# A change to a kernel

A Trainium2 kernel in raw Bass. Each change is traced through the code before it is run; then its result is given, and at the end why.

## The inputs

From the reference program:

~~~python
kernel_name = 'mk_macaron_d1_jaxref_r4_edfe48'
_drawn_inputs = setup_inputs
def setup_inputs(seed: int=0):
    np.random.seed(seed)
    _w = jnp.asarray
    def _L0_attn_setup():
        import jax, jax.numpy as jnp
        import numpy as np
        B, T, D = (2, 512, 256)
        H = 16
        HD = D // H
        WINDOW = 128
        N_GLOBAL = 1
        SCALE = 1.0 / np.sqrt(HD)
        def _attend_mask(T):
            idx = jnp.arange(T)
            dist = jnp.abs(idx[:, None] - idx[None, :])
            attend = dist <= WINDOW
            glb = idx < N_GLOBAL
            attend = attend | glb[:, None] | glb[None, :]
            return attend
        key = jax.random.key(seed)
        ks = jax.random.split(key, 5)
        scale_w = 1.0 / np.sqrt(D)
        return {'x': jax.random.normal(ks[0], (B, T, D), dtype=jnp.float32), 'Wq': jax.random.normal(ks[1], (D, D), dtype=jnp.float32) * scale_w, 'Wk': jax.random.normal(ks[2], (D, D), dtype=jnp.float32) * scale_w, 'Wv': jax.random.normal(ks[3], (D, D), dtype=jnp.float32) * scale_w, 'Wo': jax.random.normal(ks[4], (D, D), dtype=jnp.float32) * scale_w}
    _L0_attn_in = _L0_attn_setup()
    def _L0_ffn_setup():
        import jax, jax.numpy as jnp
        import numpy as np
        CAPACITY_FACTOR = 1.25
        key = jax.random.key(seed)
        ks = jax.random.split(key, 6)
        B, S, H, E = (4, 1024, 256, 8)
        scale = 1.0 / np.sqrt(H)
        return {'tokens': jax.random.normal(ks[0], (B, S, H), dtype=jnp.float32), 'gate_w': jax.random.normal(ks[1], (E, H), dtype=jnp.float32) * scale, 'w1': jax.random.normal(ks[2], (E, H, H), dtype=jnp.float32) * scale, 'b1': jax.random.normal(ks[3], (E, H), dtype=jnp.float32) * 0.01, 'w2': jax.random.normal(ks[4], (E, H, H), dtype=jnp.float32) * scale, 'b2': jax.random.normal(ks[5], (E, H), dtype=jnp.float32) * 0.01}
    _L0_ffn_in = _L0_ffn_setup()
    _d = {'L0_attn_x': _L0_attn_in['x'], 'L0_attn_Wq': _L0_attn_in['Wq'], 'L0_attn_Wk': _L0_attn_in['Wk'], 'L0_attn_Wv': _L0_attn_in['Wv'], 'L0_attn_Wo': _L0_attn_in['Wo'], 'L0_ffn_gate_w': _L0_ffn_in['gate_w'], 'L0_ffn_w1': _L0_ffn_in['w1'], 'L0_ffn_b1': _L0_ffn_in['b1'], 'L0_ffn_w2': _L0_ffn_in['w2'], 'L0_ffn_b2': _L0_ffn_in['b2']}
    _x0 = _d['L0_attn_x']
    _d['L0_attn_x'] = jax.random.normal(jax.random.fold_in(jax.random.key(seed), 1), (4, 2048, 256), dtype=_x0.dtype)
    del _x0
    return _d
def setup_inputs(seed=0):
    import zlib
    import numpy as np
    out = dict(_drawn_inputs(seed))
    spreads = {}
    factors = {}
    for name, (base, spread) in spreads.items():
        noise = np.random.default_rng([zlib.crc32(name.encode()), seed]).standard_normal(out[name].shape)
        drawn = base * np.exp(spread * noise) if base else spread * noise
        out[name] = jnp.asarray(drawn.astype(out[name].dtype))
    for name, factor in factors.items():
        out[name] = (out[name] * factor).astype(out[name].dtype)
    return out
~~~

## The kernel

This version passes the check below. Parts that the changes do not touch are left out, as marked.

~~~python
import concourse.bass as bass
from concourse import mybir
from contextlib import ExitStack
FP32 = mybir.dt.float32
BF16 = mybir.dt.bfloat16
I32 = mybir.dt.int32
ALU = mybir.AluOpType
ACT = mybir.ActivationFunctionType
AX = mybir.AxisListType
B, T, D = 4, 2048, 256
H, HD = 16, 16
E = 8
N = B * T
# ... lines 14 to 16 left out
WINDOW = 128
P = 128
NT = T // P
KC = D // P
HG = 4
NG = H // HG
# ... lines 23 to 31 stand in the diff
C_PICK = C_BAND + 3 * WIN
C_DIAG = C_PICK + NG * SP
C_RANK = C_DIAG + H * VW
C_END = C_RANK + E
def build(nc, x, wqk, wback, wv, wo, gate, w1, b1, w2, b2, consts, x1, out):
    ctx = ExitStack()
    with ctx:
        def sb(name, shape, dt=FP32):
            return ctx.enter_context(nc.sbuf_tensor(name, shape, dt))
        q_stack = [sb(f"q_stack{i}", [P, HG, T], BF16) for i in range(2)]
        k_stack = [sb(f"k_stack{i}", [P, HG, T + 2 * WINDOW], BF16) for i in range(2)]
        xnT = sb("xnT", [P, KC, T])
        v_sb = sb("v_sb", [P, NT, H * VW + SP - VW])
# ... lines 45 to 51 stand in the diff
        wv_sb = sb("wv_sb", [P, KC, D])
        wo_sb = sb("wo_sb", [P, KC, D])
        gate_sb = sb("gate_sb", [P, KC, SP])
        con = sb("con", [P, C_END])
        ones = sb("ones", [P, P])
        neg_half = sb("neg_half", [P, 4])
        v0_all = sb("v0_all", [P, H * VW])
        o_raw = sb("o_raw", [P, 4 * P])
        o_add = sb("o_add", [P, 4, HG, VW])
# ... lines 61 to 71 stand in the diff
        var_eps = sb("var_eps", [P, NT])
        rstd = sb("rstd", [P, NT])
        small = sb("small", [P, 64])
        junk = sb("junk", [P, 2, WIN], BF16)
        o0_norm = sb("o0_norm", [1, H, HD])
# ... lines 77 to 82 stand in the diff
        sg_arg = probs_flat[:, 3584:3840].rearrange("p (m h) -> p m h", h=H)
        masked_o0 = probs_flat[:, 3840:3840 + H * VW]
        o0_row = probs_flat[0:1, 4112:4112 + H * VW]
        pgT = probs_flat[:, 4400:4400 + NT * SP].rearrange("p (m c) -> p m c", c=SP)
        uw = probs_flat[:, 4912:4912 + KC * SP].rearrange("p (k c) -> p k c", k=KC)
        first_scaled = probs_flat[:, 4976:4976 + NG * SP].rearrange("p (g c) -> p g c", g=NG)
        wts = rest[:, 0, :].rearrange("p (t e) -> p t e", e=E)
        ident = con[:, C_IDENT:C_IDENT + P]
        band = [con[:, C_BAND + i * WIN:C_BAND + (i + 1) * WIN] for i in range(3)]
        pick = con[:, C_PICK:C_PICK + NG * SP].rearrange("p (g c) -> p g c", g=NG)
# ... lines 93 to 95 left out
        bank = [ctx.enter_context(nc.psum_tensor(f"bank{i}", [P, 512], FP32)) for i in range(2)]
        s_banks = ctx.enter_context(nc.psum_tensor("s_banks", [P, 4, 512], FP32))
        o_bank = ctx.enter_context(nc.psum_tensor("o_bank", [P, 512], FP32))
        misc = ctx.enter_context(nc.psum_tensor("misc", [P, 512], FP32))
        names = ["x_in0", "x_in1", "x_in2", "x_in3", "consts_in", "filled", "stats_ready", "moments_ready",
                 "eps_added", "rstd_ready", "xn_ready", "xnT_psum", "xnT_ready", "v_psum", "v_ready",
# ... lines 102 to 108 stand in the diff
                 "attn_ready"]
        sems = {n: ctx.enter_context(nc.semaphore(n)) for n in names}
        nums = [s.num for s in sems.values()]
        assert max(nums) - min(nums) + 1 == len(nums)
        S = sems
        def reset():
            nc.all_engine_barrier(sems_to_clear=range(min(nums), max(nums) + 1))
        with nc.Block() as block:
            @block.sync
            def _(sp):
                for dst, src in ((con[:, :], consts), (wqk_sb[:, :, :, :], wqk), (wback_sb[:, :, :], wback),
                                 (wv_sb[:, :, :], wv), (wo_sb[:, :, :], wo), (gate_sb[:, :, 0:E], gate)):
                    sp.dma_start(dst, src).then_inc(S["consts_in"], 16)
                sp.wait_ge(S["consts_in"], 6 * 16)
# ... lines 123 to 128 left out
        def norm_block(ntiles, load=None, gate_to=None, values=False, project=False, store=None):
            chunks = ntiles // 4
            pairs = ntiles // 2
            with nc.Block() as block:
                @block.sync
                def _(sp):
                    if load:
                        load(sp)
                    if store:
                        for c in range(chunks):
                            sp.wait_ge(S["x2_ready"], 2 * c + 2)
                            sp.dma_start(store(c), x_b[:, 4 * c:4 * c + 4, :]).then_inc(S["stored"], 16)
                        sp.wait_ge(S["stored"], 16 * chunks)
                @block.vector
                def _(dve):
                    if project:
                        dve.tensor_copy(attn[0:1, 0, :], o0_norm[0:1, :, :].rearrange("p h c -> p (h c)"))\
                           .then_inc(S["dve_step"], 1)
                    def normalise(c):
# ... lines 148 to 150 left out
                        for t in range(4 * c, 4 * c + 4):
                            dve.tensor_scalar(xn[:, t % 8, :], x_b[:, t, :], mean_var[:, t, 0:1],
                                              rstd[:, t:t + 1], ALU.subtract, ALU.mult)\
                               .then_inc(S["xn_ready"], 1)
                    def take_values(u):
                        dve.wait_ge(S["v_psum"], u + 1)
                        dve.tensor_copy(v_heads[:, 2 * u, :, 0:HD],
                                        s_banks[:, u % 2, 0:D].rearrange("p (h c) -> p h c", c=HD))
                        dve.tensor_copy(v_heads[:, 2 * u + 1, :, 0:HD],
                                        s_banks[:, u % 2, D:2 * D].rearrange("p (h c) -> p h c", c=HD))\
# ... lines 161 to 166 stand in the diff
                                    x_b[:, 2 * u:2 * u + 2, :],
                                    s_banks[:, 2 + u % 2, :].rearrange("p (t d) -> p t d", t=2),
                                    x_b[:, 2 * u:2 * u + 2, :], ALU.add).then_inc(S["x2_ready"], 1)
                            dve.wait_ge(S["x2_ready"], 2 * c + 2)
                        else:
                            dve.wait_ge(S[f"x_in{c}"], 16)
                        if c:
                            dve.wait_ge(S["moments_ready"], 4 * c)
                        for t in range(4 * c, 4 * c + 4):
                            dve.bn_stats(stats[:, t % 4, :], x_b[:, t, :]).then_inc(S["stats_ready"], 1)
# ... lines 177 to 189 left out
                    if gate_to is not None:
                        dve.wait_ge(S["gate_cols"], 1)
                        if ntiles == NT:
                            dve.tensor_copy(
                                gate_to().rearrange("p (g c) e -> p g c e", g=4),
# ... lines 195 to 206 left out
                def _(act):
                    def take_attnT(u):
# ... lines 209 to 211 left out
                        act.activation(attnT[:, u % 2, :, :],
                                       s_banks[:, u % 2, :].rearrange("p (k n) -> p k n", k=KC),
                                       ACT.Copy).then_inc(S["proj_in_sbuf"], 1)
                    def take_xnT(u):
                        act.wait_ge(S["xnT_psum"], u + 1)
                        act.activation(xnT[:, :, 2 * P * u:2 * P * (u + 1)],
                                       bank[u % 2][:, :].rearrange("p (k n) -> p k n", k=KC),
                                       ACT.Copy).then_inc(S["xnT_ready"], 1)
                    for c in range(chunks + 2):
                        if project and c < chunks:
# ... lines 222 to 226 left out
                    if gate_to is not None:
                        act.wait_ge(S["gate_psum"], 1)
                        act.activation(strip_rows, misc[:, :], ACT.Copy).then_inc(S["gate_rows"], 1)
                @block.tensor
                def _(pe):
                    def project_pair(u):
# ... lines 233 to 236 left out
                        for k in range(KC):
                            for i in range(2):
                                last = pe.transpose(s_banks[:, u % 2, k * 2 * P + i * P:k * 2 * P + (i + 1) * P],
                                                    attn[:, 2 * u + i, k * P:(k + 1) * P], ident)
# ... lines 241 to 251 left out
                    def transpose_pair(u):
# ... lines 253 to 255 left out
                        for k in range(KC):
                            for i in range(2):
                                last = pe.transpose(bank[u % 2][:, k * 2 * P + i * P:k * 2 * P + (i + 1) * P],
                                                    xn[:, (2 * u + i) % 8, k * P:(k + 1) * P], ident)
# ... lines 260 to 270 left out
                    for c in range(chunks + 2):
                        if project and c < chunks:
# ... lines 273 to 283 left out
                    if gate_to is not None:
                        pe.wait_ge(S["xnT_ready"], pairs)
                        for k in range(KC):
                            for g in range(4):
                                last = pe.matmul(misc[SP * g:SP * (g + 1), :], gate_sb[:, k, :],
# ... lines 289 to 292 left out
                        if project:
                            pe.wait_ge(S["x2_ready"], pairs)
                        for c in range(4):
                            last = pe.transpose(s_banks[:, 3, P * c:P * (c + 1)],
                                                strip_rows[:, P * c:P * (c + 1)], ident)
                        last.then_inc(S["gate_cols"], 1)
            reset()
        def load_batch(dram, b):
            def load(sp):
                for c in range(NT // 4):
                    sp.dma_start(x_b[:, 4 * c:4 * c + 4, :],
                                 dram[bass.ds(b, 1), 512 * c:512 * (c + 1), :]
                                 .rearrange("o (t p) d -> p (o t) d", p=P)).then_inc(S[f"x_in{c}"], 16)
            return load
        def route():
            L = B * NT
# ... lines 309 to 315 left out
            with nc.Block() as block:
                @block.vector
                def _(dve):
                    done = [0]
                    def step(ins):
                        done[0] += 1
                        ins.then_inc(S["dve_step"], 1)
# ... lines 323 to 351 left out
                def _(act):
                    act.wait_ge(S["dve_step"], 2)
                    act.activation(tmp[1], tmp[0], ACT.Exp).then_inc(S["act_step"], 1)
# ... lines 355 to 361 left out
        def experts(src, dst):
# ... lines 363 to 372 left out
            with nc.Fori(0, N // 512) as c:
                norm_block(4, load=lambda sp: sp.dma_start(x_b[:, 0:4, :], chunk_of(src, c))
                           .then_inc(S["x_in0"], 16))
                with nc.Fori(0, E) as e:
                    kept = nc.values_load(flags[0:1, bass.ds(e, 1)], min_val=0, max_val=1)
                    with nc.If(kept != 0):
                        with nc.Block() as block:
                            @block.sync
                            def _(sp):
                                for to, frm in ((w1_sb, w1[bass.ds(e, 1)].rearrange("o p k n -> p (o k) n")),
                                                (w2_sb, w2[bass.ds(e, 1)].rearrange("o p k n -> p (o k) n")),
                                                (b1_sb, b1[bass.ds(e, 1)].rearrange("o p k -> p (o k)")),
                                                (b2_sb, b2[bass.ds(e, 1), :])):
                                    sp.dma_start(to, frm).then_inc(S["consts_in"], 16)
# ... lines 387 to 410 left out
                            def _(dve):
                                dve.tensor_copy(weight, wts[:, bass.ds(c * 4, 4), bass.ds(e, 1)]
                                                .rearrange("p t o -> p (t o)")).then_inc(S["dve_step"], 1)
                                dve.wait_ge(S["dve_step"], 1)
                                for t in range(4):
                                    dve.wait_ge(S["pe_step"], KC + t + 1)
                                    dve.scalar_tensor_tensor(out=x_b[:, t, :], in0=s_banks[:, t, 0:D],
                                                             scalar=weight[:, t:t + 1], in1=x_b[:, t, :],
                                                             op0=ALU.mult, op1=ALU.add)
                        reset()
                with nc.Block() as block:
                    @block.sync
                    def _(sp):
                        sp.dma_start(chunk_of(dst, c), x_b[:, 0:4, :]).then_inc(S["stored"], 16)
                        sp.wait_ge(S["stored"], 16)
                reset()
        def first_token_block():
            with nc.Block() as block:
                @block.tensor
                def _(pe):
                    for g in range(NG):
# ... lines 432 to 438 left out
                    pe.wait_ge(S["dve_step"], NG)
                    for k in range(KC):
                        for g in range(NG):
                            last = pe.matmul(bank[1][:, k * SP:(k + 1) * SP], wback_sb[:, g, k * P:(k + 1) * P],
                                             first_scaled[:, g, :], start=(g == 0), stop=(g == NG - 1))
                    last.then_inc(S["pe_step"], 1)
                    pe.wait_ge(S["dve_step"], NG + 1)
                    for k in range(KC):
                        for g in range(4):
                            last = pe.matmul(misc[SP * g:SP * (g + 1), :], uw[:, k, :],
# ... lines 449 to 452 left out
                    for c in range(4):
                        last = pe.transpose(s_banks[:, 0, P * c:P * (c + 1)],
                                            strip_rows[:, P * c:P * (c + 1)], ident)
                    last.then_inc(S["pe_step"], 1)
                    pe.wait_ge(S["dve_step"], NG + 2)
                    pe.transpose(bank[0][0:1, 128:256], small[:, 0:1], ident).then_inc(S["pe_step"], 1)
                    pe.wait_ge(S["dve_step"], NG + 4)
# ... lines 460 to 463 left out
                    for m in range(NT):
# ... lines 465 to 469 left out
                    pe.wait_ge(S["dve_step"], NG + 7)
# ... lines 471 to 473 left out
                def _(act):
                    act.wait_ge(S["pe_step"], 4)
                    act.activation(strip_rows, misc[:, :], ACT.Copy).then_inc(S["act_step"], 1)
                    act.wait_ge(S["dve_step"], NG + 6)
                    act.activation(pgT[:, :, 0:H], sg_arg, ACT.Exp, scale=LOGIT_SCALE)\
                       .then_inc(S["act_step"], 1)
                @block.gpsimd
                def _(pool):
                    pool.memset(v_heads[:, :, :, HD], 1.0).then_inc(S["filled"], 1)
# ... lines 483 to 485 left out
                def _(dve):
                    dve.wait_ge(S["pe_step"], 1)
                    for g in range(NG):
# ... lines 489 to 497 left out
                    cols = s_banks[:, 0, :].rearrange("p (c g e) -> p c g e", c=4, g=4)
                    dve.tensor_copy(s0T[:, :, :].rearrange("p (g c) h -> p g c h", g=4),
                                    cols.rearrange("p c g e -> p g c e")[:, :, :, H:2 * H])\
# ... lines 501 to 508 left out
                    dve.wait_ge(S["dve_step"], NG + 5)
                    dve.tensor_tensor(sg_arg,
                                      s_banks[:, 0, :].rearrange("p (m e) -> p m e", m=NT)[:, :, 0:H],
                                      small[:, 8:8 + H].unsqueeze(1).to_broadcast([P, NT, H]),
                                      ALU.subtract).then_inc(S["dve_step"], 1)
# ... lines 514 to 519 left out
                       .then_inc(S["dve_step"], 1)
                    dve.wait_ge(S["dve_step"], NG + 8)
                    heads = o0_row.rearrange("p (h c) -> p h c", c=VW)
                    dve.reciprocal(small[0:1, 48:48 + H], heads[:, :, HD]).then_inc(S["dve_step"], 1)
                    dve.wait_ge(S["dve_step"], NG + 9)
                    dve.tensor_tensor(o0_norm[0:1, :, :], heads[:, :, 0:HD],
# ... lines 526 to 534 stand in the diff
        def events(k):
            if k < A_STEPS:
                yield "A", k
# ... lines 538 to 545 stand in the diff
                yield "PV", k - LAG_PV
            if 0 <= k - LAG_OUT < A_STEPS and (k - LAG_OUT) % 4 == 3:
# ... lines 548 to 555 stand in the diff
            return 16 * STACK_DMAS * (g // 2 + 1)
        def band_block():
            with nc.Block() as block:
# ... lines 559 to 596 stand in the diff
                    def misc_bank():
                        if used[0]:
                            pe.wait_ge(S["misc_free"], used[0])
                        used[0] += 1
                    def qk(g, c):
                        misc_bank()
                        for k in range(KC):
                            last = pe.matmul(misc[:, :], wqk_sb[:, g, k, :], xnT[:, k, 512 * c:512 * (c + 1)],
                                             start=(k == 0), stop=(k == KC - 1))
                        last.then_inc(S["misc_full"], 1)
# ... lines 607 to 609 left out
                    for k in range(STEPS):
                        for kind, n in events(k):
                            if kind == "A":
                                g, t = divmod(n, NT)
                                if t == 0 or t == 7:
                                    pe.wait_ge(stack_sem(g, int(t == 7)), stacked(g))
                                for h in range(HG):
                                    i = HG * n + h
                                    if i >= 2:
                                        pe.wait_ge(S["a_free"], i - 1)
                                    for s in range(4):
                                        q = P * t + SP * s
                                        last = pe.matmul(bank[i % 2][SP * s:SP * (s + 1), 0:WIN],
                                                         q_stack[g % 2][0:KROWS, h, q:q + SP],
                                                         k_stack[g % 2][0:KROWS, h, q:q + WIN],
                                                         start=True, stop=True)
                                    last.then_inc(S["a_full"], 1)
# ... lines 627 to 643 stand in the diff
                                        pe.wait_ge(S["exp_ready"], i - 1)
                                    for h in (2 * hp, 2 * hp + 1):
                                        last = pe.matmul(s_banks[:, 2 * (i % 2) + h % 2, c0:c1],
                                                         k_stack[g % 2][:, h, WINDOW + P * j:WINDOW + P * (j + 1)],
                                                         q_stack[g % 2][:, h, P * (j - 1) + c0:P * (j - 1) + c1],
                                                         start=True, stop=True)
                                    last.then_inc(S["b_full"], 1)
                            elif kind == "PV":
                                g, i = divmod(n, NT)
                                pe.wait_ge(S["band_ready"], band_count(min(n + 1, NT * g + NT - 1)))
                                if n % 4 == 0 and n:
                                    pe.wait_ge(S["o_copied"], n // 4)
                                keys = [j for j in (i - 1, i, i + 1) if 0 <= j < NT]
                                for j in keys:
                                    for h in range(HG):
                                        head = HG * g + h
# ... lines 660 to 665 left out
                            elif kind == "OUT":
                                pe.wait_ge(S["o_copied"], n + 1)
                                misc_bank()
                                for i in range(4):
                                    last = pe.transpose(misc[:, P * i:P * (i + 1)], o_raw[:, P * i:P * (i + 1)],
                                                        ident)
                                last.then_inc(S["misc_full"], 1)
                @block.scalar
                def _(act):
                    used = [0]
                    def piece1(g, c):
                        used[0] += 1
# ... lines 678 to 684 stand in the diff
                    for k in range(STEPS):
                        for kind, n in events(k):
                            if kind == "QK":
# ... lines 688 to 696 stand in the diff
                                c0, c1 = window(j)
                                if n >= 4:
                                    act.wait_ge(S["pv_done"], n - 2)
                                for hp in range(2):
                                    i = 2 * n + hp
                                    act.wait_ge(S["b_full"], i + 1)
                                    act.activation(probs[:, j % 4, 2 * hp:2 * hp + 2, c0:c1],
                                                   s_banks[:, 2 * (i % 2):2 * (i % 2) + 2, c0:c1],
                                                   ACT.Exp, scale=LOGIT_SCALE).then_inc(S["exp_ready"], 1)
                            elif kind == "PV" and n % 4 == 3:
                                act.wait_ge(S["pv_done"], n + 1)
                                if n >= 4:
                                    act.wait_ge(S["misc_full"], used[0])
                                act.activation(o_raw[:, :], o_bank[:, :], ACT.Copy).then_inc(S["o_copied"], 1)
                            elif kind == "OUT":
                                used[0] += 1
                @block.gpsimd
                def _(pool):
                    for s in range(2):
                        pool.memset(q_stack[s][KROWS:P, :, :], 0.0).then_inc(S["pool_step"], 1)
                        pool.memset(k_stack[s][KROWS:P, :, :], 0.0).then_inc(S["pool_step"], 1)
                        pool.memset(k_stack[s][0:KROWS, :, 0:WINDOW], 0.0).then_inc(S["pool_step"], 1)
                        pool.memset(k_stack[s][0:KROWS, :, WINDOW + T:], 0.0).then_inc(S["pool_step"], 1)
                    pool.wait_ge(S["pool_step"], 8)
                    pool.memset(k_stack[0][KROWS:KROWS + 3, :, :], 1.0).then_inc(S["pool_step"], 1)
                    pool.memset(k_stack[1][KROWS:KROWS + 3, :, :], 1.0).then_inc(S["pool_step"], 1)
                    pool.wait_ge(S["pool_step"], 10)
                    pool.sem_inc(S["filled"], 1)
                    def piece3(g, c):
                        n = 4 * g + c
# ... lines 727 to 735 stand in the diff
                        for kind, n in events(k):
                            if kind == "QK":
                                piece3(*n)
                            elif kind == "B":
                                g, j = divmod(n, NT)
                                pool.wait_ge(S["exp_ready"], 2 * n + 2)
                                if j > 0:
                                    part = probs[:, j % 4, :, 0:P]
                                    pool.affine_select(out=part, in_=part, compare_op=ALU.is_ge, fill=0.0,
                                                       base=0, pattern=[[0, HG], [1, P]],
                                                       channel_multiplier=-1).then_inc(S["band_ready"], 1)
                                if j < NT - 1:
                                    part = probs[:, j % 4, :, 2 * P:3 * P]
                                    pool.affine_select(out=part, in_=part, compare_op=ALU.is_ge, fill=0.0,
                                                       base=0, pattern=[[0, HG], [-1, P]],
# ... lines 751 to 757 stand in the diff
                                    glob_term[:, :, :, :],
                                    v0_all[:, VW * HG * g:VW * HG * (g + 1)]
                                    .rearrange("p (o h c) -> p o h c", o=1, c=VW).to_broadcast([P, 4, HG, VW]),
                                    p0[:, g, 4 * quartet:4 * quartet + 4, :].unsqueeze(3)
                                    .to_broadcast([P, 4, HG, VW]), ALU.mult).then_inc(S["glob_ready"], 1)
                @block.vector
                def _(dve):
                    used = [0]
# ... lines 766 to 783 stand in the diff
                                g, t = divmod(n, NT)
                                mask = band[0 if t == 0 else 2 if t == NT - 1 else 1]
                                for h in range(HG):
                                    i = HG * n + h
                                    dve.wait_ge(S["a_full"], i + 1)
# ... lines 789 to 818 stand in the diff
                                   .then_inc(S["misc_free"], 1)
                                dve.wait_ge(S["misc_free"], used[0])
                                dve.tensor_copy(neg_max[1][:, :], neg_rest[:, :]).then_inc(S["max_piece"], 1)
                                dve.wait_ge(S["max_piece"], 3 * n + 2)
                                dve.tensor_tensor(neg_max[2][:, :], neg_rest[:, :], neg_max[1][:, :],
                                                  ALU.subtract).then_inc(S["max_piece"], 1)
                            elif kind == "OUT":
                                g, quartet = divmod(n, 4)
                                used[0] += 1
                                dve.wait_ge(S["misc_full"], used[0])
# ... lines 829 to 831 left out
                                dve.tensor_tensor(
                                    o_add[:, :, :, :].rearrange("p t h c -> p (t h) c"),
                                    misc[:, :].rearrange("p (th c) -> p th c", c=SP)[:, :, 0:VW],
# ... lines 835 to 837 left out
                                dve.reciprocal(recip[:, :, :], o_add[:, :, :, HD]).then_inc(S["misc_free"], 1)
                                dve.wait_ge(S["misc_free"], used[0])
                                dve.tensor_tensor(
                                    attn[:, 4 * quartet:4 * quartet + 4, HG * HD * g:HG * HD * (g + 1)]
                                    .rearrange("p t (h c) -> p t h c", c=HD),
                                    o_add[:, :, :, 0:HD],
                                    recip[:, :, :].unsqueeze(3).to_broadcast([P, 4, HG, HD]), ALU.mult)\
                                   .then_inc(S["attn_ready"], 1)
            reset()
        with nc.Fori(0, B) as b:
            norm_block(NT, load=load_batch(x, b), gate_to=lambda: logits[:, bass.ds(b * NT, NT), :])
# ... lines 849 to 851 left out
        with nc.Fori(0, B) as b:
            def load(sp):
                with sp.If(first_any != 0):
                    load_batch(x1, b)(sp)
                with sp.Else():
                    load_batch(x, b)(sp)
# ... lines 858 to 864 stand in the diff
        with nc.If(second_any != 0):
            experts(out, out)
def constants():
    import numpy as np
    con = np.zeros((P, C_END), np.float32)
# ... lines 870 to 873 left out
    outside = (c < r) | (c > 2 * WINDOW + r)
    key_first = SP * strip - WINDOW + c
    key_last = P * (NT - 1) + key_first
    for i, bad in enumerate((outside | (key_first < 0), outside, outside | (key_last >= T))):
        con[:, C_BAND + i * WIN:C_BAND + (i + 1) * WIN] = np.where(bad, MASKED, 0.0)
    pick = con[:, C_PICK:C_PICK + NG * SP].reshape(P, NG, SP)
    pick = np.zeros((P, NG, SP), np.float32)
    for p in range(P):
        for g in range(NG):
            half, row = divmod(p, HG * HD)
            pick[p, g, H * half + HG * g + row // HD] = 1.0
    con[:, C_PICK:C_PICK + NG * SP] = pick.reshape(P, -1)
# ... lines 886 to 894 left out
def kernel(**inputs):
# ... lines 896 to 900 left out
    n = HG * HD
    wqk = np.stack([np.concatenate([chunked(wq.T)[:, :, g * n:(g + 1) * n], chunked(wk.T)[:, :, g * n:(g + 1) * n]],
                                   axis=2) for g in range(NG)], axis=1)
    wback = np.stack([np.concatenate([wk[g * n:(g + 1) * n], wq[g * n:(g + 1) * n]], axis=0)
                      for g in range(NG)], axis=1)
    laid = {
        "x": a["attn_x"], "wqk": wqk, "wback": wback, "wv": chunked(a["attn_Wv"].T), "wo": chunked(a["attn_Wo"].T),
        "gate": chunked(a["ffn_gate_w"].T),
        "w1": np.stack([chunked(a["ffn_w1"][e].T) for e in range(E)]),
        "b1": a["ffn_b1"].reshape(E, KC, P).transpose(0, 2, 1),
        "w2": np.stack([chunked(a["ffn_w2"][e].T) for e in range(E)]),
# ... lines 912 to 915 left out
    for name, array in laid.items():
        arrays[f"in_{name}"] = np.ascontiguousarray(array)
        args[name] = nc.dram_tensor(f"in_{name}", array.shape, FP32, kind="ExternalInput").ap()
    x1 = nc.dram_tensor("x1_scratch", (B, T, D), FP32, kind="Internal").ap()
    out = nc.dram_tensor("out_x", (B, T, D), FP32, kind="ExternalOutput").ap()
# ... lines 921 to 923 left out
~~~

## The check

Each version is built for the chip and then run in the instruction-level simulator with its race detector on. The run must end, and the outputs must be finite and agree with the reference within bounds. A version can fail by a data race, a semaphore race, a deadlock, NaN or inf, wrong values, a read of memory that it has not written, or a refusal by the build. The simulator fills memory that was never written with NaN and refuses most reads of bytes that still belong to an earlier tile.

## Change 1, to the kernel above

~~~diff
--- before.py
+++ after.py
@@ -23,9 +23,9 @@
 SP = 32
 VW = HD + 1
 WIN = 2 * WINDOW + SP
-TERMS_Q = (0, 0, 1, 1, 0, 2)
-TERMS_K = (0, 1, 0, 1, 2, 0)
-KROWS = HD * len(TERMS_Q)
+TERMS = 6
+KROWS = HD * TERMS
+HALF = T // 2
 MASKED = -1.0e30
 C_IDENT = 0
 C_BAND = C_IDENT + P
@@ -45,7 +45,7 @@
         probs = sb("probs", [P, 4, HG, 3 * P])
         attn = sb("attn", [P, NT, D])
         x_b = sb("x_b", [P, NT, D])
-        piece = [sb(f"piece{i}", [P, T], BF16) for i in range(3)]
+        piece0 = sb("piece0", [P, TERMS, HALF], BF16)
         rest = sb("rest", [P, 2, 512])
         wqk_sb = sb("wqk_sb", [P, NG, KC, P])
         wback_sb = sb("wback_sb", [P, NG, D])
@@ -61,11 +61,11 @@
         glob_term = sb("glob_term", [P, 4, HG, VW])
         recip = sb("recip", [P, 4, HG])
         s0T = sb("s0T", [P, NT, H])
-        row_max = sb("row_max", [P, NG, 2, HG, 8])
-        p0_arg = sb("p0_arg", [P, 8, HG])
+        row_max = sb("row_max", [P, NG, HG, NT])
+        p0_arg = sb("p0_arg", [P, NT, HG])
         p0 = sb("p0", [P, NG, NT, HG])
-        neg_max = [sb(f"neg_max{i}", [8 * HG, P], BF16) for i in range(3)]
-        neg_rest = sb("neg_rest", [8 * HG, P])
+        neg_max = [sb(f"neg_max{i}", [NT * HG, P], BF16) for i in range(3)]
+        neg_rest = sb("neg_rest", [NT * HG, P])
         logits = sb("logits", [P, B * NT, E])
         stats = sb("stats", [P, 4, 6])
         mean_var = sb("mean_var", [P, NT, 2])
@@ -77,6 +77,8 @@
         flags = sb("flags", [1, E + 1], I32)
         probs_flat = probs[:, :, :, :].rearrange("p a h n -> p (a h n)")
         attn_flat = attn[:, :, :].rearrange("p t d -> p (t d)")
+        piece = [piece0[:, :, :], x_b[:, :, :].rearrange("p t d -> p (t d)").bitcast(BF16)
+                 [:, 0:TERMS * HALF].rearrange("p (s n) -> p s n", s=TERMS)]
         xn = probs_flat[:, 0:8 * D].rearrange("p (t d) -> p t d", t=8)
         attnT = probs_flat[:, 2048:3072].rearrange("p (s k n) -> p s k n", s=2, k=KC)
         strip_rows = probs_flat[:, 3072:3584]
@@ -102,7 +104,7 @@
                  "gate_psum", "gate_rows", "gate_cols", "logits_ready",
                  "proj_in_psum", "proj_in_sbuf", "proj_psum", "x2_ready", "stored",
                  "pe_step", "dve_step", "act_step", "pool_step",
-                 "misc_full", "misc_free", "piece1_ready", "rest_ready", "piece2_ready", "piece3_ready",
+                 "misc_full", "misc_free", "piece1_ready", "piece2_ready", "piece3_ready", "slots_ready",
                  "stack00", "stack01", "stack10", "stack11", "a_full", "a_free",
                  "max_piece", "max_stacked", "p0_diff", "p0_arg_ready", "p0_ready",
                  "b_full", "exp_ready", "band_ready", "pv_done", "o_copied", "glob_ready", "o_added",
@@ -161,6 +163,7 @@
                            .then_inc(S["v_ready"], 1)
                     for c in range(chunks):
                         if project:
+                            dve.wait_ge(S[f"x_in{c}"], 16)
                             for u in (2 * c, 2 * c + 1):
                                 dve.wait_ge(S["proj_psum"], u + 1)
                                 dve.tensor_tensor(
@@ -526,9 +529,10 @@
                                       small[0:1, 48:48 + H].unsqueeze(2).to_broadcast([1, H, HD]), ALU.mult)
             reset()
         A_STEPS = NG * NT
-        LAG_B, LAG_PV, LAG_OUT = NT, NT + 2, NT + 3
+        LAG_B, LAG_PV, LAG_OUT = NT + 3, NT + 5, NT + 6
         STEPS = A_STEPS + LAG_OUT + 1
         QK_AT = {3: 0, 6: 1, 9: 2, 12: 3}
+        SLOTS_AT = {8: 0, 14: 1}
         def band_count(n):
             g, j = divmod(n, NT)
             return g * (2 * NT - 2) + min(1 + 2 * j, 2 * NT - 2)
@@ -538,8 +542,13 @@
                 g, t = divmod(k, NT)
                 if g + 1 < NG and t in QK_AT:
                     yield "QK", (g + 1, QK_AT[t])
-            if k >= 1 and k <= A_STEPS and k % 8 == 0:
-                yield "MAX", (k - 1) // 8
+                if g + 1 < NG and t in SLOTS_AT:
+                    yield "SLOTS", (g + 1, SLOTS_AT[t])
+            if 1 <= k <= A_STEPS and k % NT == 0:
+                yield "MAX", k // NT - 1
+            for half, at in enumerate((12, 19)):
+                if k >= at and (k - at) % NT == 0 and (k - at) // NT + 1 < NG:
+                    yield "STACK", ((k - at) // NT + 1, half)
             if 0 <= k - LAG_B < A_STEPS:
                 yield "B", k - LAG_B
             if 0 <= k - LAG_PV < A_STEPS:
@@ -548,8 +557,8 @@
                 yield "OUT", (k - LAG_OUT) // 4
         def window(j):
             return (P if j == 0 else 0), (2 * P if j == NT - 1 else 3 * P)
-        STACK_DMAS = 2 * HG * len(TERMS_Q)
-        MAX_STACKED = 16 * 3 * HG
+        STACK_DMAS = 2 * HG
+        MAX_STACKED = 16 * 3
         def stack_sem(g, half):
             return S[f"stack{g % 2}{half}"]
         def stacked(g):
@@ -559,38 +568,29 @@
                 @block.sync
                 def _(sp):
                     def stack(g, half):
-                        cols = slice(half * T // 2, (half + 1) * T // 2)
-                        kcols = slice(WINDOW + half * T // 2, WINDOW + (half + 1) * T // 2)
-                        for i, (a, c) in enumerate(zip(TERMS_Q, TERMS_K)):
-                            rows = slice(HD * i, HD * (i + 1))
-                            for h in range(HG):
-                                q_from = slice(HD * h, HD * (h + 1))
-                                k_from = slice(HD * (HG + h), HD * (HG + h + 1))
-                                sp.dma_start(q_stack[g % 2][rows, h, cols], piece[a][q_from, cols])\
-                                  .then_inc(stack_sem(g, half), 16)
-                                sp.dma_start(k_stack[g % 2][rows, h, kcols], piece[c][k_from, cols])\
-                                  .then_inc(stack_sem(g, half), 16)
+                        q_cols = slice(half * HALF, (half + 1) * HALF)
+                        k_cols = slice(WINDOW + half * HALF, WINDOW + (half + 1) * HALF)
+                        sp.wait_ge(S["slots_ready"], 7 * (2 * g + half + 1))
+                        for h in range(HG):
+                            sp.dma_start(q_stack[g % 2][0:KROWS, h, q_cols],
+                                         piece[half][HD * h:HD * (h + 1), :, :]).then_inc(stack_sem(g, half), 16)
+                            sp.dma_start(k_stack[g % 2][0:KROWS, h, k_cols],
+                                         piece[half][HD * (HG + h):HD * (HG + h + 1), :, :])\
+                              .then_inc(stack_sem(g, half), 16)
                     for half in range(2):
-                        sp.wait_ge(S["piece3_ready"], 2 * half + 2)
                         stack(0, half)
                     for k in range(STEPS):
                         for kind, n in events(k):
                             if kind == "MAX":
-                                g, half = divmod(n, 2)
                                 sp.wait_ge(S["max_piece"], 3 * n + 3)
                                 for i in range(3):
-                                    for h in range(HG):
-                                        sp.dma_start(q_stack[g % 2][KROWS + i:KROWS + i + 1, h,
-                                                                    half * T // 2:(half + 1) * T // 2],
-                                                     neg_max[i][8 * h:8 * h + 8, :])\
-                                          .then_inc(S["max_stacked"], 16)
-                        g, t = divmod(k, NT)
-                        if g + 1 < NG and t in (9, 15):
-                            half = int(t == 15)
-                            sp.wait_ge(S["piece3_ready"], 4 * (g + 1) + 2 * half + 2)
-                            if g >= 1:
-                                sp.wait_ge(S["b_full"], 2 * (NT * (g - 1) + (NT if half else 9)))
-                            stack(g + 1, half)
+                                    sp.dma_start(q_stack[n % 2][KROWS + i:KROWS + i + 1, :, :], neg_max[i][:, :])\
+                                      .then_inc(S["max_stacked"], 16)
+                            elif kind == "STACK":
+                                g, half = n
+                                if g >= 2:
+                                    sp.wait_ge(S["b_full"], 2 * (NT * (g - 2) + (NT if half else 9)))
+                                stack(g, half)
                 @block.tensor
                 def _(pe):
                     used = [0]
@@ -627,17 +627,16 @@
                             elif kind == "QK":
                                 qk(*n)
                             elif kind == "MAX":
-                                g, half = divmod(n, 2)
-                                pe.wait_ge(S["a_free"], 8 * HG * (n + 1))
+                                pe.wait_ge(S["a_free"], NT * HG * (n + 1))
                                 misc_bank()
-                                pe.transpose(misc[0:8 * HG, 0:P],
-                                             row_max[:, g, half, :, :].rearrange("p h t -> p (h t)"), ident)\
+                                pe.transpose(misc[0:NT * HG, 0:P],
+                                             row_max[:, n, :, :].rearrange("p h t -> p (h t)"), ident)\
                                   .then_inc(S["misc_full"], 1)
                             elif kind == "B":
                                 g, j = divmod(n, NT)
                                 c0, c1 = window(j)
-                                if j == 0 or j == 7:
-                                    pe.wait_ge(S["max_stacked"], MAX_STACKED * (2 * g + 1 + int(j == 7)))
+                                if j == 0:
+                                    pe.wait_ge(S["max_stacked"], MAX_STACKED * (g + 1))
                                 for hp in range(2):
                                     i = 2 * n + hp
                                     if i >= 2:
@@ -678,7 +677,7 @@
                         if g >= 1:
                             act.wait_ge(stack_sem(g - 1, c // 2), stacked(g - 1))
                         act.wait_ge(S["misc_full"], used[0])
-                        act.activation(piece[0][:, 512 * c:512 * (c + 1)], misc[:, :], ACT.Copy)\
+                        act.activation(piece[c // 2][:, 0, 512 * (c % 2):512 * (c % 2 + 1)], misc[:, :], ACT.Copy)\
                            .then_inc(S["piece1_ready"], 1)
                     for c in range(4):
                         piece1(0, c)
@@ -688,9 +687,8 @@
                                 piece1(*n)
                             elif kind == "MAX":
                                 used[0] += 1
-                                g, half = divmod(n, 2)
                                 act.wait_ge(S["p0_arg_ready"], n + 1)
-                                act.activation(p0[:, g, 8 * half:8 * half + 8, :], p0_arg[:, :, :], ACT.Exp,
+                                act.activation(p0[:, n, :, :], p0_arg[:, :, :], ACT.Exp,
                                                scale=LOGIT_SCALE).then_inc(S["p0_ready"], 1)
                             elif kind == "B":
                                 g, j = divmod(n, NT)
@@ -727,9 +725,10 @@
                         if g >= 1:
                             pool.wait_ge(stack_sem(g - 1, c // 2), stacked(g - 1))
                         pool.wait_ge(S["piece2_ready"], n + 1)
-                        cols = slice(512 * c, 512 * (c + 1))
-                        pool.tensor_tensor(piece[2][:, cols], rest[:, c % 2, :], piece[1][:, cols],
-                                           ALU.subtract).then_inc(S["piece3_ready"], 1)
+                        cols = slice(512 * (c % 2), 512 * (c % 2 + 1))
+                        pool.tensor_tensor(piece[c // 2][:, 4, cols], rest[:, c % 2, :],
+                                           piece[c // 2][:, 3, cols], ALU.subtract)\
+                            .then_inc(S["piece3_ready"], 1)
                     for c in range(4):
                         piece3(0, c)
                     for k in range(STEPS):
@@ -751,7 +750,7 @@
                                                        channel_multiplier=1).then_inc(S["band_ready"], 1)
                             elif kind == "OUT":
                                 g, quartet = divmod(n, 4)
-                                pool.wait_ge(S["p0_ready"], 2 * g + 1 + quartet // 2)
+                                pool.wait_ge(S["p0_ready"], g + 1)
                                 if n:
                                     pool.wait_ge(S["o_added"], n)
                                 pool.tensor_tensor(
@@ -766,18 +765,32 @@
                     def split(g, c):
                         n = 4 * g + c
                         used[0] += 1
-                        cols = slice(512 * c, 512 * (c + 1))
+                        half = piece[c // 2]
+                        cols = slice(512 * (c % 2), 512 * (c % 2 + 1))
                         dve.wait_ge(S["piece1_ready"], n + 1)
                         if n >= 2:
                             dve.wait_ge(S["piece3_ready"], n - 1)
-                        dve.tensor_tensor(rest[:, c % 2, :], misc[:, :], piece[0][:, cols], ALU.subtract)\
+                        dve.tensor_tensor(rest[:, c % 2, :], misc[:, :], half[:, 0, cols], ALU.subtract)\
                            .then_inc(S["misc_free"], 1)
                         if g >= 1:
                             dve.wait_ge(stack_sem(g - 1, c // 2), stacked(g - 1))
                         dve.wait_ge(S["misc_free"], used[0])
-                        dve.tensor_copy(piece[1][:, cols], rest[:, c % 2, :]).then_inc(S["piece2_ready"], 1)
+                        dve.tensor_copy(half[:, 3, cols], rest[:, c % 2, :]).then_inc(S["piece2_ready"], 1)
+                    def fill_slots(g, half):
+                        n = 2 * g + half
+                        buf = piece[half]
+                        q_rows, k_rows = slice(0, P // 2), slice(P // 2, P)
+                        dve.wait_ge(S["piece2_ready"], 2 * n + 2)
+                        dve.wait_ge(S["piece3_ready"], 2 * n + 2)
+                        for rows, to, frm in ((q_rows, 5, 4), (q_rows, 1, 0), (k_rows, 2, 0), (k_rows, 5, 0),
+                                              (q_rows, 2, 3), (k_rows, 1, 3)):
+                            dve.tensor_copy(buf[rows, to, :], buf[rows, frm, :]).then_inc(S["slots_ready"], 1)
+                        dve.wait_ge(S["slots_ready"], 7 * n + 1)
+                        dve.tensor_copy(buf[q_rows, 4, :], buf[q_rows, 0, :]).then_inc(S["slots_ready"], 1)
                     for c in range(4):
                         split(0, c)
+                        if c % 2:
+                            fill_slots(0, c // 2)
                     for k in range(STEPS):
                         for kind, n in events(k):
                             if kind == "A":
@@ -789,30 +802,28 @@
                                     dve.tensor_tensor_reduce(
                                         out=junk[:, i % 2, :], in0=bank[i % 2][:, 0:WIN], in1=mask, scale=1.0,
                                         scalar=s0T[:, t, HG * g + h:HG * g + h + 1], op0=ALU.add, op1=ALU.max,
-                                        accum_out=row_max[:, g, t // 8, h, t % 8:t % 8 + 1]).then_inc(S["a_free"], 1)
+                                        accum_out=row_max[:, g, h, t:t + 1]).then_inc(S["a_free"], 1)
                             elif kind == "QK":
                                 split(*n)
+                            elif kind == "SLOTS":
+                                fill_slots(*n)
                             elif kind == "MAX":
-                                g, half = divmod(n, 2)
                                 used[0] += 1
                                 if n:
                                     dve.wait_ge(S["max_stacked"], MAX_STACKED * n)
                                     dve.wait_ge(S["p0_ready"], n)
                                 dve.wait_ge(S["misc_full"], used[0])
-                                turned = misc[0:8 * HG, 0:P]
+                                turned = misc[0:NT * HG, 0:P]
                                 dve.tensor_scalar(neg_max[0][:, :], turned, -1.0, None, ALU.mult)\
                                    .then_inc(S["max_piece"], 1)
-                                dve.wait_ge(S["a_free"], 8 * HG * (n + 1))
-                                first = 1 if half == 0 else 0
-                                ins = dve.tensor_tensor(
-                                    p0_arg[:, first:8, :], s0T[:, 8 * half + first:8 * half + 8, HG * g:HG * g + HG],
-                                    row_max[:, g, half, :, first:8].rearrange("p h t -> p t h"), ALU.subtract)
-                                if half == 0:
-                                    ins.then_inc(S["p0_diff"], 1)
-                                    dve.memset(p0_arg[:, 0, :], MASKED)
-                                    dve.wait_ge(S["p0_diff"], g + 1)
-                                    ins = dve.memset(p0_arg[0:1, 1, :], MASKED)
-                                ins.then_inc(S["p0_arg_ready"], 1)
+                                dve.wait_ge(S["a_free"], NT * HG * (n + 1))
+                                dve.tensor_tensor(
+                                    p0_arg[:, 1:NT, :], s0T[:, 1:NT, HG * n:HG * n + HG],
+                                    row_max[:, n, :, 1:NT].rearrange("p h t -> p t h"), ALU.subtract)\
+                                   .then_inc(S["p0_diff"], 1)
+                                dve.memset(p0_arg[:, 0, :], MASKED)
+                                dve.wait_ge(S["p0_diff"], n + 1)
+                                dve.memset(p0_arg[0:1, 1, :], MASKED).then_inc(S["p0_arg_ready"], 1)
                                 dve.wait_ge(S["max_piece"], 3 * n + 1)
                                 dve.scalar_tensor_tensor(out=neg_rest[:, :], in0=turned, scalar=-1.0,
                                                          in1=neg_max[0][:, :], op0=ALU.mult, op1=ALU.subtract)\
@@ -858,7 +869,7 @@
             norm_block(NT, load=load, values=True)
             first_token_block()
             band_block()
-            norm_block(NT, gate_to=lambda: logits[:, bass.ds(b * NT, NT), :], project=True,
+            norm_block(NT, load=load, gate_to=lambda: logits[:, bass.ds(b * NT, NT), :], project=True,
                        store=lambda c: out[bass.ds(b, 1), 512 * c:512 * (c + 1), :]
                        .rearrange("o (t p) d -> p (o t) d", p=P))
         second_any = route()
~~~

### Trace

1. Hunks in order.
- Constants: `TERMS = 6`, `KROWS = 96` as before, `HALF = 1024`.
- `piece0` [128, 6, 1024] bf16 replaces three [128, 2048] bf16 tiles.
- `row_max` becomes [P, 4, 4, 16], `p0_arg` [P, 16, 4], `neg_max` and `neg_rest` 64 partitions.
- `piece[1]` aliases `x_b` as bf16.
- Semaphore `rest_ready` goes, `slots_ready` comes.
- `norm_block` with `project` waits on `x_in{c}`.
- Lags become 19, 21, 22. There are new `SLOTS` and `STACK` events, and one `MAX` per group.
- `STACK_DMAS = 8`, `MAX_STACKED = 48`. The sync queue issues 8 stack DMAs per half and 3 max DMAs.
- PE, ACT, Pool and DVE index the new layouts. `fill_slots` is new on DVE.
- The last `norm_block` reloads `x_b`.

2. Space and shapes. `piece0` is 6·1024·2 = 12288 bytes per partition, equal to 3·2048·2. `p0_arg` grows by 128 bytes. The alias takes 6144 of the 8192 bf16 elements in a row of `x_b`. A stack DMA reads 16 partitions × 6 × 1024 and writes 96 partitions × 1024, 98304 elements each side. A max DMA reads 64 × 128 and writes 1 × 4 × 2048, 8192 each side, in (h, t, p) order on both. Each side steps partitions in dim 0 only. The Trainium skill does not say how unequal shapes are paired; element counts and flat order agree.

3. Term pairing. Slot 0 holds p0 (ACT), slot 3 holds p1 (DVE), slot 4 holds p2 (Pool). After `fill_slots`, the q rows are 5←4, 1←0, 2←3, 4←0, giving (0,0,1,1,0,2). The k rows are 2←0, 5←0, 1←3, giving (0,1,0,1,2,0). These equal the old `TERMS_Q` and `TERMS_K`. Destination row is d·6+s for both q and k, so the contraction pairs the same products. All six slots are written on all 128 partitions before the DMA, and the partition ranges start at 0 and 64, both operands alike.

4. Ordering inside `fill_slots`. Is slot 4 of the q rows overwritten before copy 1 reads it? `dve.wait_ge(S["slots_ready"], 7 * n + 1)` comes first and is met by copy 1 itself, for n = 0 at value 1 and n = 7 at value 50. The other copies write disjoint row and slot pairs and read slots 0 and 3. Slot 3 is covered by `piece2_ready >= 2n+2` and slot 4 by `piece3_ready >= 2n+2`. Slot 0 is covered by the `piece1_ready` wait in `split`. With n = 2g+half, 2n+2 = 4g+2·half+2, which is both chunks of that half. `stack` waits for 7(n+1), all seven copies.

5. Reuse of a piece buffer. Writers for group g wait on `stack_sem(g - 1, c // 2)` at `stacked(g - 1)`: ACT in `piece1`, Pool in `piece3`, DVE in `split`. That DMA waited for all seven `slots_ready` increments of its half of g−1, so the earlier DVE reads of that buffer are finished too. `stacked(g)` = 128·(g//2+1): 128 for g = 0, 1 and 256 for g = 2, 3, with 8 DMAs × 16 per use. The second use of `stack00` is issued after `slots_ready` for (2,0), which follows waits on 128, so the count cannot be mixed.

6. Timing of STACK. `STACK` (g,0) falls at k = 12+16(g−1) and (g,1) at k = 19+16(g−1). `SLOTS` (g,0) is at t = 8 and (g,1) at t = 14, both earlier. PE needs half 0 at A k = 16g and half 1 at k = 16g+7; for g = 1 these are 16 and 23, against 12 and 19. A at t ≤ 6 reads k columns up to 768+96+288 = 1152, exactly the end of half 0 (128+1024). On the sync queue, MAX n = 0 at k = 16 comes before `STACK` (1,1) at 19 and needs only A up to k = 15. ACT `piece1(2,2)` at k = 25 waits on `stack11`, issued at 19. No wait points forward.

7. Overwrite of stacks for g ≥ 2. `STACK` (2,0) at k = 28 waits for `b_full >= 18`, B n = 0..8, the last at k = 27. Columns 0..1023 of q are read by B j ≤ 8, since j = 9 starts at 1024, so the wait covers them. `STACK` (2,1) at k = 35 waits for 32, B n = 15 at k = 34. For g = 3 the values are 50 (n = 24, k = 43 < 44) and 64 (n = 31, k = 50 < 51). A reads of group g−2 are earlier matmuls, and the Trainium skill page "PSUM — Partial Sum Buffer" states that matmuls complete in program order.

8. Max rows. MAX n = 2 at k = 48 writes rows 96..98 of `q_stack[0]`, all columns. Group 0's B reads them up to k = 34. Is the DMA ordered after those reads? It waits for `max_piece >= 9`, DVE waited on `misc_full` from the PE transpose at k = 48, and that transpose follows those matmuls. The sync queue also waited for `b_full >= 32` at k = 35. For n = 3 it waited for 64 at k = 51. B (g,0) at k = 16g+19 waits for 48(g+1), issued at 16g+16. `neg_max` reuse waits for 48n, and the next increments come only after that wait.

9. `p0` path. `p0_diff`, `p0_arg_ready` and `p0_ready` each rise once per group. OUT at k−22 = 16g+3 waits for `p0_ready >= g+1`, produced at k = 16g+16 < 16g+25. `p0_arg` reuse waits for `p0_ready >= n`. The memset of column 0 carries no increment but precedes the signalling memset on the same in-order queue, and it is disjoint from the subtract's columns 1..15. The row `0:1, 1` memset waits on `p0_diff`. `row_max` is fully written at `a_free >= 64(n+1)`.

10. `misc` sequence. QK and MAX counters advance through the same `events` on PE, ACT and DVE. `SLOTS` and `STACK` touch no counter. OUT at k ≡ 1 mod 4 follows PV n%4 = 3 at k ≡ 0 mod 4, the same spacing as before, and B to PV stays 2. STEPS = 87 covers the last OUT at k = 85.

11. The alias on `x_b`. `band_block` starts after a `reset()` barrier, and no printed line of it or of `first_token_block` reads `x_b` as x. The projecting `norm_block` now reloads it with `load`, and `dve.wait_ge(S[f"x_in{c}"], 16)` stands before the residual add of chunk c. The store waits for `x2_ready >= 2c+2`, and the loads precede it on the sync queue. Both `If` arms give 16 per semaphore. Lines 862 to 868 are left out, so the body around `load` is taken only as printed. The loads read `x` or `x1` and the stores write `out`, which are different tensors.

12. Weighing. No count disagrees and no wait points at a later event. The riskiest new access is the overwrite of `q_stack` and `k_stack` by `STACK` for g ≥ 2, one step behind the last B read, closed by `sp.wait_ge(S["b_full"], 2 * (NT * (g - 2) + (NT if half else 9)))`. Second is the build's handling of the 16-to-96 partition DMA and the bitcast alias. The forecast is a pass.

Verdict before the run: it passes the check (chance of passing: 72 in 100).

### Result

The version passed the check.

## Why change 1 passed

A near version failed with a data race:

~~~text
RaceCondition: Serialization hazard (Pool instruction with Q7 core 0 reading SBUF partitions 64-79 then Pool instruction with Q7 core 4 reading SBUF partitions 64-79): the earlier instruction is Pool instruction #79 and engine Pool is only synchronized with Pool instructions through #75 when the current instruction issues; two Q7 cores both reading, or both writing, the same 16 SBUF partitions at the same time can corrupt data and hang the Pool engine (seen on trn2 hardware). Make the Pool engine wait for the earlier instruction's completion before it issues the current one.
Earlier instruction:
[cut]
~~~

From that version to this one (the hunks that bear on the fault; 5 others are left out):

~~~diff
--- before.py
+++ after.py
@@ -725,8 +727,7 @@
                         pool.wait_ge(S["piece2_ready"], n + 1)
                         cols = slice(512 * (c % 2), 512 * (c % 2 + 1))
-                        for rows, slot in ((slice(0, P // 2), 5), (slice(P // 2, P), 4)):
-                            pool.tensor_tensor(piece[c // 2][rows, slot, cols], rest[rows, c % 2, :],
-                                               piece[c // 2][rows, 3, cols], ALU.subtract)\
-                                .then_inc(S["piece3_ready"], 1)
+                        pool.tensor_tensor(piece[c // 2][:, 4, cols], rest[:, c % 2, :],
+                                           piece[c // 2][:, 3, cols], ALU.subtract)\
+                            .then_inc(S["piece3_ready"], 1)
                     for c in range(4):
                         piece3(0, c)
@@ -776,14 +777,19 @@
                         dve.wait_ge(S["misc_free"], used[0])
                         dve.tensor_copy(half[:, 3, cols], rest[:, c % 2, :]).then_inc(S["piece2_ready"], 1)
-                        if c % 2:
-                            q_rows, k_rows = slice(0, P // 2), slice(P // 2, P)
-                            dve.wait_ge(S["piece2_ready"], n + 1)
-                            for rows, to, frm in ((q_rows, 1, 0), (q_rows, 4, 0), (k_rows, 2, 0), (k_rows, 5, 0),
-                                                  (q_rows, 2, 3), (k_rows, 1, 3)):
-                                ins = dve.tensor_copy(half[rows, to, :], half[rows, frm, :])
-                                if to in (2, 1) and frm == 3 or to in (4, 5):
-                                    ins.then_inc(S["slots_ready"], 1)
+                    def fill_slots(g, half):
+                        n = 2 * g + half
+                        buf = piece[half]
+                        q_rows, k_rows = slice(0, P // 2), slice(P // 2, P)
+                        dve.wait_ge(S["piece2_ready"], 2 * n + 2)
+                        dve.wait_ge(S["piece3_ready"], 2 * n + 2)
+                        for rows, to, frm in ((q_rows, 5, 4), (q_rows, 1, 0), (k_rows, 2, 0), (k_rows, 5, 0),
+                                              (q_rows, 2, 3), (k_rows, 1, 3)):
+                            dve.tensor_copy(buf[rows, to, :], buf[rows, frm, :]).then_inc(S["slots_ready"], 1)
+                        dve.wait_ge(S["slots_ready"], 7 * n + 1)
+                        dve.tensor_copy(buf[q_rows, 4, :], buf[q_rows, 0, :]).then_inc(S["slots_ready"], 1)
                     for c in range(4):
                         split(0, c)
+                        if c % 2:
+                            fill_slots(0, c // 2)
                     for k in range(STEPS):
                         for kind, n in events(k):
~~~

The fragile place is `piece3` on Pool. The third term belongs in slot 5 for q rows and slot 4 for k rows. The near version wrote it with two instructions, over `slice(0, P // 2)` and `slice(P // 2, P)`.

Q7 cores count from the operand's start partition, so in the second instruction core 0 reads partitions 64-79, the earlier access of the message. Core 4 on 64-79 means an operand starting at 0 with more than 64 partitions, likely an `affine_select` on `probs` or the `glob_term` product, with no wait on `piece3_ready` between them.

The rule comes from the message: two cores must not both read, or both write, the same 16 partitions at once. The hazard is real on trn2. The Trainium skill page "GPSIMD Engine Reference" states that consecutive Pool instructions are no barrier between cores.

This version issues one `pool.tensor_tensor(piece[c // 2][:, 4, cols], ...)` over all 128 partitions, so each core keeps its own 16. `fill_slots` moves the q rows on DVE with `(q_rows, 5, 4)`, and `dve.wait_ge(S["slots_ready"], 7 * n + 1)` holds the overwrite of slot 4 until that copy is done. The unchanged memsets starting at `KROWS` are closed by `pool.wait_ge(S["pool_step"], 10)`. A chip run is not shown.

The trace in hindsight. Steps 3 to 8 carried the forecast, and their counts recompute: 50 for n = 7, `b_full` 18, 32, 50, 64, column 1152. The trace never examined the partition range of `piece3` or its Pool neighbours, where the near version broke.

Step 6 is too narrow in "needs only A up to k = 15": `events` yields A before MAX at k = 16, so on PE and DVE the MAX work also stands behind A n = 16, which waits on `stack10`. That stack is issued at k = 12, so the conclusion holds.

Step 11 is false in "Lines 862 to 868 are left out": `load` is printed whole, and the last hunk of the change prints the rest of the loop body through `second_any = route()`.

Steps 2 and 3 assumed flat-order pairing for the 16-to-96 partition DMA. The pass settles that, and the bitcast alias, for the build and the simulator only.

To carry over. When a change adds or reshapes a Pool compute instruction, check its start partition against the Pool instructions near it. An operand starting at 64 puts core 0 on partitions that core 4 serves in a full-height instruction, and where both instructions read, or both write, the same 16 partitions, it needs a completion wait or an explicit drain between the two.
